# A change to a kernel

A Trainium2 kernel in raw Bass. Each change is traced through the code before it is run; then its result is given, and at the end why.

## The inputs

From the reference program:

~~~python
kernel_name = 'mk_flamingo_gated_d1_seqx_r4_c527e0'
~~~

The reference program's inputs, by name, type and shape:

~~~text
x: float32 [8, 112, 256]
ctx_1024: float32 [8, 375, 256]
g_xattn: float32 [1]
g_ffn: float32 [1]
L0_xattn_gamma_x: float32 [256]
L0_xattn_beta_x: float32 [256]
L0_xattn_gamma_l: float32 [256]
L0_xattn_beta_l: float32 [256]
L0_xattn_Wq: float32 [256, 512]
L0_xattn_Wkv: float32 [256, 1024]
L0_xattn_Wo: float32 [512, 256]
L0_ffn_Wg: float32 [256, 8]
L0_ffn_W1: float32 [8, 256, 1024]
L0_ffn_b1: float32 [8, 1024]
L0_ffn_W2: float32 [8, 1024, 256]
L0_ffn_b2: float32 [8, 256]
~~~

## The kernel

This version passes the check below. Parts that the changes do not touch are left out, as marked.

~~~python
from contextlib import ExitStack
import concourse.bass as bass
from concourse import mybir
from concourse.alu_op_type import AluOpType as ALU
F32 = mybir.dt.float32
F32R = mybir.dt.float32r
I32 = mybir.dt.int32
ACT = mybir.ActivationFunctionType
AX = mybir.AxisListType.X
B, M, D = 8, 112, 256
J = 375
H, DH = 8, 64
INNER = H * DH
E, FF = 8, 1024
P = 128
KD = D // P
JT, JR = 3, J // 3
# ... lines 18 to 22 left out
TOK = B * M
HALF = TOK // 2
FB = FF // P
# ... lines 26 to 29 left out
T = 2 * P
# ... lines 31 to 33 left out
XROWS = E * REGION + T
ROW = D + 2
# ... lines 36 to 38 left out
LATE = slice(B - 2, B)
class Tally:
    def __init__(self, sem, per):
        self.sem, self.per = sem, per
    def start(self, eng):
        eng.sem_inc(self.sem, self.per + 1)
    def at(self, t, p, n):
        return t * (2 * self.per) + (self.per * (p + 1) + 1 + n)
class Steps:
    def __init__(self, sem):
        self.sem, self.n = sem, 0
# ... lines 50 to 53 left out
class Router:
    def __init__(self, keep, sem):
        each = [M, B, E]
        self.eprob, self.left, self.rest, self.hit, self.key, self.first, self.second, self.pnorm, self.rank = (
            keep(n, each) for n in ("eprob", "left", "rest", "hit", "key", "first", "second", "pnorm", "rank"))
        self.red = keep("red", [M, 9, B])
        self.lower, self.ones = keep("lower", [M, M]), keep("ones", [M, M])
        self.base = keep("base", [M, E])
        self.slots = keep("slots", [M, 2, B], I32)
# ... lines 63 to 74 left out
    def pick_first(self, dve, logits, c, n):
        self.step(dve, dve.tensor_reduce(self.red[:, 0, c], logits, AX, ALU.max))
        dve.tensor_tensor(self.left[:, c], logits, self.over(0, c), ALU.subtract).then_inc(self.left_done, 1)
        self.largest(dve, logits, self.first, 0, c)
# ... lines 79 to 85 left out
    def weigh(self, dve, rows1, rows2, gates, c, n):
# ... lines 87 to 99 left out
        dve.tensor_scalar(rows1[:, c, D], red[:, 7, c], gates[0:M, 1:2], None, ALU.mult).then_inc(self.gated, 1)
        dve.tensor_scalar(rows2[:, c, D], red[:, 8, c], gates[0:M, 1:2], None, ALU.mult).then_inc(self.gated, 1)
# ... lines 102 to 108 left out
    def scatter(self, pool, rows_dram, rows1, rows2, b):
        for c, rows in enumerate((rows1, rows2)):
            pool.indirect_dma_start(out=rows_dram, out_offset=bass.IndirectOffsetOnAxis(
                ap=self.slots[:, c, b:b + 1], axis=0), in_=rows[:, b, :], in_offset=None) \
                .then_inc(self.scattered, 16)
def build_program(nc, x, ctx, g_xattn, g_ffn, gamma_x, beta_x, gamma_l, beta_l, wq, wkv, wo,
                  wg, w1, b1, w2, b2, rope, out):
    rows_dram = nc.dram_tensor("rows_scratch", [XROWS, ROW], F32).ap()
    acc_dram = nc.dram_tensor("acc_scratch", [TOK + T, D], F32).ap()
    with ExitStack() as whole:
        def keep(name, shape, dt=F32):
            return whole.enter_context(nc.sbuf_tensor(name, shape, dt))
        x_all = keep("x_all", [M, B, D])
        ident = keep("ident", [P, P])
        gates = keep("gates", [P, 2])
        neg_half = keep("neg_half", [P, B])
        ws, wn = keep("w_first", [P, 2, KD * FF]), keep("w_next", [P, 2, KD * FF])
        (w1s, w2s), (w1n, w2n) = ((w[:, 0].rearrange("p (k f) -> p k f", k=KD),
                                   w[:, 1].rearrange("p (f d) -> p f d", f=FB)) for w in (ws, wn))
        tokh, tokl = keep("tokh", [P, KD, TOK], F32R), keep("tokl", [P, KD, TOK], F32R)
        rows1 = keep("rows1", [M, B, ROW])
        x2 = rows1[:, :, 0:D]
        rows2 = keep("rows2", [M, B, ROW])
        blank = keep("blank", [P, 2, ROW])
        wide = keep("wide_h", [P, KD, FF], F32R), keep("wide_l", [P, KD, FF], F32R)
        deep = keep("deep_h", [P, FB, D], F32R), keep("deep_l", [P, FB, D], F32R)
        logit = keep("logit", [M, 2, E])
        def sem(name):
            return whole.enter_context(nc.semaphore(name))
# ... lines 138 to 149 stand in the diff
        def sb(name, shape, dt=F32):
# ... lines 151 to 158 stand in the diff
        wqh, wql = (w[:, 0:4, :].rearrange("p (k a) d -> p k (a d)", k=KD) for w in deep)
        wof = sb("wof", [P, HP, D])
        wg_t = sb("wg_t", [P, KD, E])
        tokf = sb("tokf", [P, 2, KD, M])
        affine = sb("affine", [P, 4, KD])
        rope_t = sb("rope_t", [JR, 2, JT, DH])
        krot = sb("krot", [JR, 2, INNER])
        kcos, ksin = krot[:, 0], krot[:, 1]
        affine_rows = krot[0:4 * KD, 0, 0:P]
        xn = x2
# ... lines 169 to 171 left out
        kall = wn[:].rearrange("p a f -> p (a f)")[:, 0:HP * TOK].rearrange("p (h m) -> p h m", h=HP)
        vall = ws[0:M].rearrange("p a f -> p (a f)").rearrange("p (b c) -> p b c", b=B)
# ... lines 174 to 191 left out
        tp, pk, pv, po = ps("tp"), ps("pk"), ps("pv"), ps("po")
# ... lines 193 to 200 left out
        turned, tokf_done, logit_done = sem("turned"), sem("tokf_done"), sem("logit_done")
# ... lines 202 to 214 left out
        ch_done, cl_done = tally("ch_done", 2), tally("cl_done", 2)
        kproj_done, vproj_done = tally("kproj_done", JT), tally("vproj_done", JT)
        kraw_done, rope_done = tally("kraw_done", JT), tally("rope_done", JT)
        krow_done, ktr_done = tally("krow_done", JT), tally("ktr_done", JT)
        keys_done, vals_done, lat_done = tally("keys_done", JT), tally("vals_done", JT), tally("lat_done", 3)
        score_done, max_done, exp_done = tally("score_done", H), tally("max_done", H), tally("exp_done", H)
        inv_done = tally("inv_done", H)
        ptr_done, probt_done = tally("ptr_done", H), tally("probt_done", H)
        av_done, out_done, heads_done = tally("av_done", HP), tally("out_done", HP), tally("heads_done", HP)
# ... lines 224 to 230 stand in the diff
        GROUP_BANKS = [pk, pv, sc[0], sc[1]]
        VALUES_BEHIND = (9, 10, 11, 12, 13, 15, 16, 17)
        def columns(g):
            return slice(g * HALF, (g + 1) * HALF)
        def turn_bank(b):
            return pk if b % 2 else tp
        LEAD = 10
        AHEAD = 15
        VALUES_AT = (2, 4, 6, 8)
# ... lines 240 to 275 left out
        def rotate(eng, t, p, j):
            eng.wait_ge(krow_done.sem, krow_done.at(t, p, j))
            eng.wait_ge(kraw_done.sem, kraw_done.at(t, p, j + 1))
            eng.tensor_tensor(kcos.rearrange("q (h c) -> q h c", h=H),
                              krow[:, j].rearrange("q (h c) -> q h c", h=H),
                              rope_t[:, 0, j:j + 1, :].broadcast_to([JR, H, DH]), ALU.mult)
            eng.tensor_tensor(
                ksin.rearrange("q (h s c) -> q h s c", h=H, s=2),
                krow[:, j].rearrange("q (h s c) -> q h s c", h=H, s=2)[:, :, ::-1, :],
                rope_t[:, 1, j:j + 1, :].rearrange("q a (s c) -> q a s c", s=2)
# ... lines 286 to 293 stand in the diff
            load_latents(0)
            load_latents(1)
            sp.dma_start(w2s[:, 0:4, :].rearrange("p (k a) d -> p k (a d)", k=KD),
                         wq.rearrange("(k p) n -> p k n", p=P)).then_inc(wq_loaded, 16)
            def load_context(t, p):
                sp.wait_ge(ctr_done.sem, ctr_done.at(t, p, -2))
                sp.dma_start(ctx_t[:, p], ctx[2 * t + p].rearrange("(a r) d -> r a d", a=JT)) \
                    .then_inc(ctx_loaded[p], 16)
            sp.dma_start(w1s[:, :, :], wkv.rearrange("(k p) n -> p k n", p=P)).then_inc(wkv_loaded, 16)
            load_context(0, 0)
            load_context(0, 1)
            sp.dma_start(wof[:], wo.rearrange("(k p) n -> p k n", p=P)).then_inc(wo_loaded, 16)
            with sp.Fori(1, B // 2) as t:
                load_context(t, 0)
                load_context(t, 1)
            sp.wait_ge(blank_set, 3)
            for n in range(2):
                sp.dma_start(rows_dram.rearrange("(a s p) c -> s p a c", s=2, p=P)[n],
                             blank[:, n:n + 1, :].broadcast_to([P, XROWS // T, ROW])).then_inc(filled, 16)
            sp.wait_ge(lat_done.sem, lat_done.at(B // 2 - 1, 1, 3))
# ... lines 314 to 321 stand in the diff
            pool.memset(neg_half[:], -0.5).then_inc(const_set, 1)
            pool.wait_ge(const_set, 2)
            pool.affine_select(out=ident[:], in_=ident[:], compare_op=ALU.not_equal, fill=1.0, base=0,
                               pattern=[[-1, P]], channel_multiplier=1).then_inc(ident_set, 1)
            def latent_rstd(g):
                c = slice(g * (B // 2), (g + 1) * (B // 2))
                pool.wait_ge(lmv_done, c.stop)
                pool.tensor_scalar(lvar[:, c], lmv[:, c, 1], 1.0 + EPS, EPS * EPS, ALU.mult, ALU.add) \
                    .then_inc(lvar_done, 1)
                pool.wait_ge(lvar_done, g + 1)
                pool.tensor_tensor(lrstd[:, c], lvar[:, c], neg_half[0:M, c], ALU.pow).then_inc(lrstd_done, 1)
            def set_tables():
# ... lines 334 to 343 left out
                for rows in (rows1, rows2):
                    pool.iota(rows[:, :, D + 1].bitcast(I32), pattern=[[M, B]], base=0, channel_multiplier=1) \
                        .then_inc(set_, 1)
            def latents(s):
                if s == 0:
                    pool.wait_ge(whi_done, 3)
                    pool.tensor_tensor(wkvl[:, :, INNER:], w1s[:, :, INNER:], wkvh[:, :, INNER:].bitcast(F32),
# ... lines 351 to 362 left out
            pool.tensor_tensor(deep[1][:, 0:4, :], w2s[:, 0:4, :], deep[0][:, 0:4, :].bitcast(F32),
                               ALU.subtract).then_inc(wql_done, 1)
            latent_rstd(1)
            pool.dma_start(rope_t[:], rope).then_inc(small_loaded, 16)
            for n, g in enumerate((g_xattn, g_ffn)):
                pool.dma_start(gates[:, n:n + 1], g.rearrange("(a b) -> a b", b=1).broadcast_to([P, 1])) \
                    .then_inc(small_loaded, 16)
            pool.dma_start(wg_t[:], wg.rearrange("(k p) e -> p k e", p=P)).then_inc(small_loaded, 16)
# ... lines 371 to 374 left out
            def prepare(t, p, s, first=False):
                if s == 0:
                    pool.wait_ge(cvar_done.sem, cvar_done.at(t, p, 2))
                    pool.tensor_tensor(crstd[:], cvar[:], neg_half[0:JR, 0:JT], ALU.pow).then_inc(crstd_done.sem, 1)
# ... lines 379 to 391 left out
            def output_rstd(t, p):
                pool.wait_ge(ovar_done.sem, ovar_done.at(t, p, 2))
                pool.tensor_tensor(orstd[:], ovar[:], neg_half[0:M, 0:1], ALU.pow).then_inc(orstd_done.sem, 1)
            def keep_x1(t, p):
                pool.wait_ge(x1_done.sem, x1_done.at(t, p, 1))
                pool.tensor_copy(x_all[:, bass.ds(2 * t + p, 1), :].rearrange("q a d -> q (a d)"), x1row[:]) \
# ... lines 398 to 402 left out
            def copy_rows(t, p):
                row = bass.ds(2 * t + p, 1)
                pool.wait_ge(x2_done.sem, x2_done.at(t, p, 1))
                pool.tensor_copy(rows2[:, row, 0:D].rearrange("q a d -> q (a d)"),
                                 x2[:, row, :].rearrange("q a d -> q (a d)")).then_inc(row_copied.sem, 1)
# ... lines 408 to 410 left out
            def scatter_rows(first, last):
                for b in range(first, last):
                    router.scatter(pool, rows_dram, rows1, rows2, b)
            def head(t, p, h, previous, following, after):
# ... lines 415 to 418 left out
                if h == H - 1 and not following:
                    pool.wait_ge(filled, 32)
                    pool.wait_ge(row_copied.sem, row_copied.at(t, p, 0))
                    pool.wait_ge(router.tables_set, 2 * E + 5)
                    pool.wait_ge(router.gated, 2)
                    pool.wait_ge(router.slots_done, 1)
                    scatter_rows(0, B - 3)
            def close(t, p):
                for h in range(H, END):
                    late_rstd(t, p, h, None)
                    late_copy(t, p, h, None)
# ... lines 430 to 437 stand in the diff
                act.wait_ge(ltr_done, g + 1)
                for k in range(KD):
                    act.activation(tokh[:, k, columns(g)], (sc, pt)[g][k][:, 0:HALF], ACT.Identity,
                                   scale=affine[:, 2, k:k + 1], bias=affine[:, 3, k:k + 1]).then_inc(lhigh_done, 1)
            def high_weights(c):
                act.wait_ge(wkv_loaded, 16)
                act.copy(wkvh[:, :, c], w1s[:, :, c]).then_inc(whi_done, 1)
            def keep_queries(g, a):
# ... lines 446 to 448 left out
            def latents(s):
                if s == 5:
                    act.wait_ge(small_loaded, 4 * 16)
                    act.activation(gates[:], gates[:], ACT.Tanh).then_inc(tanh_done, 1)
            for n, v in enumerate((gamma_x, beta_x, gamma_l, beta_l)):
# ... lines 454 to 456 left out
            act.copy(deep[0][:, 0:4, :], w2s[:, 0:4, :]).then_inc(whi_done, 1)
# ... lines 458 to 466 left out
            def split_context(t, p, n):
# ... lines 468 to 470 left out
                for k in range(KD):
                    last = act.activation(cf[:, PART[n], k, :], tp[:, 0:tiles * KD * JR]
                                          .rearrange("q (j k r) -> q j k r", j=tiles, k=KD)[:, :, k, :], ACT.Identity,
                                          scale=affine[:, 0, k:k + 1], bias=affine[:, 1, k:k + 1])
                last.then_inc(cf_done.sem, 1)
# ... lines 476 to 482 left out
            def keep_value(t, p, j):
                act.wait_ge(vproj_done.sem, vproj_done.at(t, p, j + 1))
                act.wait_ge(av_done.sem, av_done.at(t, p, -HP))
                act.copy(vals[0:JR, p, j], pv[0:JR, :]).then_inc(vals_done.sem, 1)
# ... lines 487 to 527 left out
            def high_out(t, p, a):
                act.wait_ge(av_done.sem, av_done.at(t, p, a + 1))
                act.wait_ge(wo_done.sem, wo_done.at(t, p, 0))
# ... lines 531 to 537 left out
            def head(t, p, h, previous, following, after):
# ... lines 539 to 549 left out
                if not following:
                    if h == 0:
                        act.wait_ge(w1_loaded[0], 16)
                        act.wait_ge(vproj_done.sem, vproj_done.at(t, p, JT))
                    if h in (0, 1):
                        act.copy(wide[0][:, h], w1s[:, h]).then_inc(w1h_done, 1)
                    if h == 3:
                        act.wait_ge(w2_loaded[0], 16)
                        act.copy(deep[0][:, 0:4, :], w2s[:, 0:4, :]).then_inc(w2h_done, 1)
# ... lines 559 to 567 left out
                        keep_turned(B - 2)
            def keep_turned(b):
                act.wait_ge(turned, b + 1)
                if b >= 2:
                    act.wait_ge(logit_done, b - 1)
                act.copy(tokf[:, b % 2], turn_bank(b)[:, 0:KD * M].rearrange("q (k m) -> q k m", k=KD)) \
                    .then_inc(tokf_done, 1)
            def close(t, p):
                for h in range(H, END):
# ... lines 577 to 584 stand in the diff
                c.start(dve)
            dve.memset(keys[:, :, :, JA:JP], 0.0).then_inc(pad_set, 1)
            dve.memset(prob[:, :, JA:PP], 0.0).then_inc(pad_set, 1)
            def latent_stats(g):
                dve.wait_ge(x_loaded[g], 16)
                half = range(g * (B // 2), (g + 1) * (B // 2))
                for b in half:
                    dve.bn_stats(lstat[:, b, :], x_all[:, b, :]).then_inc(lstat_done, 1)
                for b in half:
                    dve.wait_ge(lstat_done, b + 1)
                    dve.bn_aggr(lmv[:, b, :], lstat[:, b, :]).then_inc(lmv_done, 1)
            def latent_norm(g):
# ... lines 597 to 599 left out
                for b in half:
                    dve.tensor_scalar(xn[:, b, :], x_all[:, b, :], lmv[:, b, 0:1], lrstd[:, b:b + 1],
                                      ALU.subtract, ALU.mult).then_inc(lnorm_done, 1)
            def split_latents(g):
# ... lines 604 to 609 left out
                for k in range(KD):
                    dve.wait_ge(lfull_done, KD * g + k + 1)
                    dve.tensor_tensor(tokl[:, k, columns(g)], lf[k], tokh[:, k, columns(g)].bitcast(F32),
# ... lines 613 to 623 left out
            def latents(s):
                if s == 1:
                    dve.wait_ge(whi_done, 2)
                    dve.tensor_tensor(wkvl[:, :, 0:INNER], w1s[:, :, 0:INNER], wkvh[:, :, 0:INNER].bitcast(F32),
# ... lines 628 to 709 left out
            def output(t, p, part):
                row = bass.ds(2 * t + p, 1)
                if part == 0:
                    dve.wait_ge(wo_done.sem, wo_done.at(t, p, 1))
                    dve.wait_ge(x1_kept.sem, x1_kept.at(t, p, 0))
                    dve.scalar_tensor_tensor(x1row[:], po[0:M, 0:D], gates[0:M, 0:1],
                                             x_all[:, row, :].rearrange("q a d -> q (a d)"), ALU.mult, ALU.add) \
# ... lines 717 to 723 left out
                if part == 2:
                    dve.wait_ge(orstd_done.sem, orstd_done.at(t, p, 1))
                    dve.tensor_scalar(x2[:, row, :].rearrange("q a d -> q (a d)"), x1row[:],
# ... lines 727 to 733 left out
            def head(t, p, h, previous, following, after):
# ... lines 735 to 752 left out
                if not following:
                    if h in (1, 2):
                        dve.wait_ge(w1h_done, h)
                        dve.tensor_tensor(wide[1][:, h - 1], w1s[:, h - 1], wide[0][:, h - 1].bitcast(F32),
                                          ALU.subtract).then_inc(w1l_done, 1)
                    if h == 4:
                        dve.wait_ge(w2h_done, 1)
                        dve.tensor_tensor(deep[1][:, 0:4, :], w2s[:, 0:4, :], deep[0][:, 0:4, :].bitcast(F32),
                                          ALU.subtract).then_inc(w2l_done, 1)
                    if h == 3:
                        dve.wait_ge(router.tables_set, 2 * E + 5)
                        dve.wait_ge(logit_done, B - 2)
                        router.pick_first(dve, pv[0:M, 0:(B - 2) * E].rearrange("q (b e) -> q b e", e=E), EARLY, 0)
                    if h == 4:
                        router.pick_second(dve, EARLY, 0)
                    if h == 5:
                        router.weigh(dve, rows1, rows2, gates, EARLY, 0)
                    if h == 6:
                        router.place(dve, pv[0:M, B * E:(2 * B - 2) * E].rearrange("q (b e) -> q b e", e=E), EARLY, 0)
            def close(t, p):
                for h in range(H, END):
                    late_heads(t, p, h, None)
                    late_output(t, p, h, None)
# ... lines 776 to 783 stand in the diff
            def product(dst, terms):
                for n, (ah, al, bh, bl) in enumerate(terms):
                    pe.matmul(dst, ah, bh, start=n == 0, stop=False)
                    pe.matmul(dst, ah, bl, start=False, stop=False)
                    last = pe.matmul(dst, al, bh, start=False, stop=n == len(terms) - 1)
                return last
            pe.wait_ge(ident_set, 1)
            def turn_latents(g):
                half = range(g * (B // 2), (g + 1) * (B // 2))
                pe.wait_ge(lnorm_done, half.stop)
                for k in range(KD):
                    for n, b in enumerate(half):
                        last = pe.transpose((sc, pt)[g][k][:, n * M:(n + 1) * M], xn[:, b, k * P:(k + 1) * P],
                                            ident[0:M, 0:M])
                last.then_inc(ltr_done, 1)
            def latent_queries(g, a):
# ... lines 800 to 806 left out
                product(GROUP_BANKS[n % 4][:, 0:HALF],
                        [(wqh[:, k, c], wql[:, k, c], tokh[:, k, columns(g)], tokl[:, k, columns(g)])
                         for k in range(KD)]).then_inc(qgroup_done, 1)
            def latent_keys(g, a):
# ... lines 811 to 818 left out
                product(GROUP_BANKS[n % 4][:, 0:HALF],
                        [(wkvh[:, k, c], wkvl[:, k, c], tokh[:, k, columns(g)], tokl[:, k, columns(g)])
                         for k in range(KD)]).then_inc(kgroup_done, 1)
            def latent_values(b):
# ... lines 823 to 827 left out
                product(pt[b % 2][0:M, :], [(tokh[:, k, c], tokl[:, k, c], wkvh[:, k, INNER:], wkvl[:, k, INNER:])
# ... lines 829 to 842 left out
            pe.transpose(po[:, 0:4 * KD], affine_rows, ident[0:4 * KD, 0:4 * KD]).then_inc(affine_tr, 1)
# ... lines 844 to 848 left out
            def transpose_context(t, p, n):
# ... lines 850 to 854 left out
                for i, j in enumerate(range(PART[n].start, PART[n].stop)):
                    for k in range(KD):
                        last = pe.transpose(tp[:, (i * KD + k) * JR:(i * KD + k + 1) * JR],
                                            ctx_t[:, p, j, k * P:(k + 1) * P], ident[0:JR, 0:JR])
                last.then_inc(ctr_done.sem, 1)
# ... lines 860 to 867 left out
            def project_values(t, p, j):
                pe.wait_ge(vals_done.sem, vals_done.at(t, p, j))
                product(pv[0:JR, :], [(ch[:, j, k], cl[:, j, k], wkvh[:, k, INNER:], wkvl[:, k, INNER:])
                                      for k in range(KD)]).then_inc(vproj_done.sem, 1)
            def transpose_keys(t, p, j):
# ... lines 873 to 877 left out
                for a in range(HP):
                    last = pe.transpose(key_bank(j)[:, a * P:a * P + JR], krow[:, j, a * P:(a + 1) * P],
                                        ident[0:JR, 0:JR])
                last.then_inc(ktr_done.sem, 1)
# ... lines 882 to 913 left out
            def transpose_probs(t, p, h):
                pe.wait_ge(exp_done.sem, exp_done.at(t, p, h + 1))
                pe.wait_ge(probt_done.sem, probt_done.at(t, p, h - 1))
                for j in range(NT):
                    last = pe.transpose(pt[h % 2][0:JR, j * M:(j + 1) * M],
                                        prob[:, prob_at(h), j * JR:(j + 1) * JR], ident[0:M, 0:M])
                last.then_inc(ptr_done.sem, 1)
            def values(t, p, a):
# ... lines 922 to 934 left out
                for u in range(2):
                    r = slice(u * DH, (u + 1) * DH)
                    h = 2 * a + u
                    last = pe.matmul(po[r, M:2 * M], inv[:, p, h:h + 1].broadcast_to([M, DH]), ident[0:M, 0:M],
                                     start=True, stop=True, tile_position=(0, u * DH))
                last.then_inc(av_done.sem, 1)
# ... lines 941 to 948 left out
            def head(t, p, h, previous, following, after):
# ... lines 950 to 959 left out
                if not following:
                    if 1 <= h < 4:
                        logits(t, p, 2 * h - 2)
                        logits(t, p, 2 * h - 1)
# ... lines 964 to 970 left out
            def turn(t, p, b):
# ... lines 972 to 978 left out
                for k in range(KD):
                    last = pe.transpose(turn_bank(b)[:, k * M:(k + 1) * M], x2[:, b, k * P:(k + 1) * P],
                                        ident[0:M, 0:M])
                last.then_inc(turned, 1)
            def logits(t, p, b):
# ... lines 984 to 989 left out
                for k in range(KD):
                    last = pe.matmul(pv[0:M, b * E:(b + 1) * E], tokf[:, b % 2, k], wg_t[:, k],
                                     start=k == 0, stop=k == KD - 1)
                last.then_inc(logit_done, 1)
            def place_early():
                pe.wait_ge(router.hits_done, 1)
                n = B - 2
                dst = pv[0:M, B * E:(B + n) * E].rearrange("q (b e) -> q b e", e=E)
# ... lines 998 to 1004 left out
            def close(t, p):
                for h in range(H, END):
                    late_values(t, p, h, None)
                    late_projection(t, p, h, None)
                turn(t, p, B - 1)
                logits(t, p, B - 2)
                logits(t, p, B - 1)
            def project_output(t, p):
                pe.wait_ge(heads_done.sem, heads_done.at(t, p, HP))
                pe.wait_ge(wo_loaded, 16)
                for a in range(HP):
# ... lines 1016 to 1030 stand in the diff
        count, over, ends = sb("count", [1, E]), sb("over", [1, E]), sb("ends", [1, E])
        pairs8, past6, pasto = sb("pairs8", [1, E, E]), sb("past6", [1, EXTRA, E]), sb("pasto", [1, EXTRA, E])
        which, owner, begun = sb("which", [1, EXTRA]), sb("owner", [1, EXTRA]), sb("begun", [1, EXTRA])
        line, gap = sb("line", [1, EXTRA]), sb("gap", [1, EXTRA])
        plan = sb("plan", [1, 2, EXTRA], I32)
        b1rows = sb("b1rows", [E * FB, P])
        b1t = sb("b1t", [P, E * FB])
        b2x = sb("b2x", [B * E, B, D])
        w1h = wide[0], sb("w1h_odd", [P, KD, FF], F32R)
        w1l = wide[1], sb("w1l_odd", [P, KD, FF], F32R)
        w2h = deep[0], sb("w2h_odd", [P, FB, D], F32R)
        w2l = deep[1], sb("w2l_odd", [P, FB, D], F32R)
        raw1 = w1s, w1n, sb("w1_third", [P, KD, FF])
        raw2 = w2s, w2n, sb("w2_third", [P, FB, D])
# ... lines 1045 to 1049 left out
        pxt, py = ps("pxt"), [ps("py0"), ps("py1")]
        ph = [ps(f"ph{n}") for n in range(3)]
        pm = [ps("pm0"), ps("pm1")]
        small_loaded, b2_loaded = sem("esmall_loaded"), sem("b2_loaded")
        ptables_set, b2x_set, plan_done = sem("ptables_set"), sem("b2x_set"), sem("plan_done")
        ptr_done, pT_done, btr_done, b1t_done = (sem(n) for n in ("eptr_done", "pT_done", "btr_done", "b1t_done"))
        b2_done, b2_added, acc_set = sem("b2_done"), sem("b2_added"), sem("acc_set")
        xt_loaded = [sem(f"xt_loaded{n}") for n in range(3)]
        tr_done, th_done, tl_done = sem("tr_done"), sem("th_done"), sem("tl_done")
# ... lines 1059 to 1067 stand in the diff
                sp.dma_start(b2x[b * E:(b + 1) * E, b, :], b2).then_inc(b2_loaded, 16)
            def load_rows(i, at):
                if i == 0:
                    sp.wait_ge(router.scattered, 16 * 2 * B)
                if i >= 3:
                    sp.wait_ge(added, 32 * (i - 2))
                sp.dma_start(xt[i % 3][:], rows_dram[at, :].rearrange("(s p) c -> p s c", p=P)) \
                    .then_inc(xt_loaded[i % 3], 16)
            def load_weights(i, e1, e2):
                r = i % RING
                if i >= RING:
                    sp.wait_ge(w1l_done, 2 * (i - RING + 1))
                sp.dma_start(raw1[r][:], e1.rearrange("(k p) f -> p k f", p=P)).then_inc(w1_loaded[r], 16)
                if i >= RING:
                    sp.wait_ge(w2l_done, 2 * (i - RING + 1))
                sp.dma_start(raw2[r][:], e2.rearrange("(f p) d -> p f d", p=P)).then_inc(w2_loaded[r], 16)
            def load_expert(i):
                if i < E:
                    load_weights(i, w1[i], w2[i])
                    return
                if i == E:
                    sp.wait_ge(plan_done, 2)
                e = sp.value_load(plan[0:1, 0, i - E:i - E + 1], min_val=0, max_val=E - 1)
                load_weights(i, w1[bass.ds(e, 1)].rearrange("a k f -> (a k) f"),
                             w2[bass.ds(e, 1)].rearrange("a f d -> (a f) d"))
            def load_tile(i):
# ... lines 1094 to 1096 left out
                at = sp.value_load(plan[0:1, 1, i - E:i - E + 1], min_val=0, max_val=XROWS - T)
                load_rows(i, bass.ds(at, T))
            load_expert(2)
            load_rows(0, slice(0, T))
            load_rows(1, slice(REGION, REGION + T))
            sp.wait_ge(b2_added, B // 2)
            sp.dma_start(acc_dram[0:TOK, :].rearrange("(b m) d -> m b d", b=B), x_all[:]).then_inc(acc_set, 16)
            for i in range(2, TILES):
                if i + 1 < TILES:
                    load_expert(i + 1)
                load_tile(i)
            sp.wait_ge(added, 32 * TILES)
# ... lines 1109 to 1116 stand in the diff
            pool.memset(b2x[:], 0.0).then_inc(b2x_set, 1)
            pool.wait_ge(ptables_set, E + 1)
            pool.affine_select(out=upto[:], in_=upto[:], compare_op=ALU.is_ge, fill=0.0, base=0,
                               pattern=[[1, E], [-1, E]], channel_multiplier=0).then_inc(ptables_set, 1)
            for i in range(EXTRA):
                pool.memset(turn6[:, i, :], float(i)).then_inc(ptables_set, 1)
                pool.memset(at6[:, i:i + 1], float(T * (i + 1))).then_inc(ptables_set, 1)
            pool.wait_ge(router.gated, 4)
            pool.wait_ge(router.slots_done, 2)
            for b in range(B - 2, B):
                router.scatter(pool, rows_dram, rows1, rows2, b)
            def add(i):
                pool.wait_ge(y0_done, i + 1)
                pool.wait_ge(y1_done, i + 1)
                if i == 0:
                    pool.wait_ge(acc_set, 16)
                else:
                    pool.wait_ge(added, 32 * i)
                for n in range(2):
                    pool.indirect_dma_start(out=acc_dram, out_offset=bass.IndirectOffsetOnAxis(
                        ap=xt[i % 3][:, n, D + 1:D + 2].bitcast(I32), axis=0), in_=yv[:, i % 2, n, :],
# ... lines 1138 to 1145 stand in the diff
            act.wait_ge(b1t_done, 1)
            def gelu(i, g, owner_of):
                n = i * GRP + g
                act.wait_ge(up_done, n + 1)
                if n >= 3:
                    act.wait_ge(hl_done, n - 2)
                for u in range(2):
                    f = 2 * g + u
                    col = slice(i * FB + f, i * FB + f + 1) if i < E else bass.ds(owner_of * FB + f, 1)
                    last = act.activation(hf[:, n % 3, u], ph[n % 3][:, u * T:(u + 1) * T], ACT.Gelu,
                                          bias=b1t[:, col])
                last.then_inc(gelu_done, 1)
            def high_up(i, k):
                if k == 0:
                    act.wait_ge(w1_loaded[i % RING], 16 * (i // RING + 1))
                    if i >= 2:
                        act.wait_ge(up_done, GRP * (i - 1))
                act.copy(w1h[i % 2][:, k], raw1[i % RING][:, k]).then_inc(w1h_done, 1)
            def high_down(i, n):
                if n == 0:
                    act.wait_ge(w2_loaded[i % RING], 16 * (i // RING + 1))
# ... lines 1167 to 1169 left out
                act.copy(w2h[i % 2][:, c], raw2[i % RING][:, c]).then_inc(w2h_done, 1)
# ... lines 1171 to 1182 left out
            for i in range(TILES):
# ... lines 1184 to 1192 left out
                if i:
                    out_rows(i - 1)
                if i + 1 < TILES:
                    high_up(i + 1, 1)
                gelu(i, 2, owner_of)
                if i + 1 < TILES:
                    high_rows(i + 1)
                    high_down(i + 1, 0)
                gelu(i, 3, owner_of)
# ... lines 1202 to 1209 stand in the diff
            router.pick_second(dve, LATE, 1)
            router.weigh(dve, rows1, rows2, gates, LATE, 1)
            router.place(dve, pm[1][0:M, 0:2 * E].rearrange("q (b e) -> q b e", e=E), LATE, 1)
            dve.wait_ge(btr_done, 1)
            dve.tensor_copy(b1t[:], pm[0][:, 0:E * FB]).then_inc(b1t_done, 1)
            dve.wait_ge(ptables_set, E + 2 + 2 * EXTRA)
            step(dve.tensor_tensor(count[:], pm[1][0:1, 2 * E:3 * E], base8[:], ALU.subtract))
            step(dve.tensor_scalar(over[:], count[:], float(T), None, ALU.is_gt))
            for n in (2, 3):
                step(dve.scalar_tensor_tensor(over[:], count[:], float(n * T), over[:], ALU.is_gt, ALU.add))
            over_all = over[:].rearrange("q (a e) -> q a e", a=1)
            step(dve.tensor_tensor(pairs8[:], upto[:], over_all.broadcast_to([1, E, E]), ALU.mult))
# ... lines 1222 to 1234 left out
            dve.wait_ge(w2h_done, 2)
            dve.tensor_tensor(w2l[0][:, GRP:], w2s[:, GRP:], w2h[0][:, GRP:].bitcast(F32), ALU.subtract) \
                .then_inc(w2l_done, 1)
            dve.wait_ge(ptr_done, 1)
            dve.tensor_copy(pT[:], pm[0][0:E * B, 0:M]).then_inc(pT_done, 1)
            for n in range(B // 2):
                dve.wait_ge(b2_done, n + 1)
                pair = x_all[:, 2 * n:2 * n + 2].rearrange("q b d -> q (b d)")
                dve.scalar_tensor_tensor(pair, pm[n % 2][0:M, :], gates[0:M, 1:2], pair, ALU.mult, ALU.add) \
# ... lines 1244 to 1258 left out
            def low_up(i, k):
                dve.wait_ge(w1h_done, KD * i + k + 1)
                dve.tensor_tensor(w1l[i % 2][:, k], raw1[i % RING][:, k], w1h[i % 2][:, k].bitcast(F32),
                                  ALU.subtract).then_inc(w1l_done, 1)
            def low_down(i, n):
                c = slice(n * GRP, (n + 1) * GRP)
                dve.wait_ge(w2h_done, 2 * i + n + 1)
                dve.tensor_tensor(w2l[i % 2][:, c], raw2[i % RING][:, c], w2h[i % 2][:, c].bitcast(F32),
                                  ALU.subtract).then_inc(w2l_done, 1)
# ... lines 1268 to 1274 left out
            for i in range(TILES):
# ... lines 1276 to 1279 left out
                if i:
                    out_rows(i - 1)
                if i + 1 < TILES:
                    low_up(i + 1, 1)
                split_hidden(i, 2)
                if i + 1 < TILES:
                    low_rows(i + 1)
                    low_down(i + 1, 0)
                split_hidden(i, 3)
# ... lines 1289 to 1296 stand in the diff
            hit = router.hit
            pe.matmul(sums, router.ones[:], router.base[:].rearrange("q (a e) -> q a e", a=1).broadcast_to([M, 3, E]),
                      start=True, stop=False)
            for b in range(B - 2):
                pe.matmul(sums, router.ones[:], hit[:, b:b + 1].broadcast_to([M, 3, E]), start=False, stop=False)
            pe.wait_ge(router.hits_done, 2)
            for b in range(B - 2, B):
                pe.matmul(sums[:, b - B + 3:3], router.ones[:], hit[:, b:b + 1].broadcast_to([M, B - b, E]),
                          start=False, stop=False)
            pe.matmul(sums[:, 0:2], router.lower[:], hit[:, LATE], start=False, stop=True) \
# ... lines 1307 to 1309 left out
            pe.transpose(pm[0][0:E * B, 0:M], router.pnorm[:].rearrange("q b e -> q (b e)"), ident[0:M, 0:M]) \
# ... lines 1311 to 1319 left out
            def turn_rows(i):
# ... lines 1321 to 1323 left out
                for k in range(KD):
                    for n in range(2):
                        c = k * T + n * P
                        last = pe.transpose(pxt[:, c:c + P], xt[i % 3][:, n, k * P:(k + 1) * P], ident[:])
                last.then_inc(tr_done, 1)
            def up(i, g):
                n = i * GRP + g
                if g == 0:
                    pe.wait_ge(w1l_done, KD * (i + 1))
# ... lines 1333 to 1336 left out
                for u in range(2):
                    dst = ph[n % 3][:, u * T:(u + 1) * T]
                    c = slice((2 * g + u) * P, (2 * g + u + 1) * P)
                    for k in range(KD):
                        pe.matmul(dst, w1h[p][:, k, c], th[:, p, k], start=k == 0, stop=False)
                        pe.matmul(dst, w1h[p][:, k, c], tl[:, p, k], start=False, stop=False)
                        last = pe.matmul(dst, w1l[p][:, k, c], th[:, p, k], start=False, stop=k == KD - 1)
                last.then_inc(up_done, 1)
            def down(i, g):
# ... lines 1346 to 1349 left out
                if g % 2 == 0:
                    pe.wait_ge(w2l_done, 2 * i + g // 2 + 1)
                pe.wait_ge(hl_done, n + 1)
                p = i % 2
                for u in range(2):
                    f = 2 * g + u
                    for s in range(2):
# ... lines 1357 to 1360 left out
                        last = pe.matmul(dst, hl[:, n % 3, u, c], w2h[p][:, f], start=False, stop=f == FB - 1)
                last.then_inc(down_done, 1)
            turn_rows(0)
            for i in range(TILES):
                up(i, 0)
                if i:
                    down(i - 1, 2)
                up(i, 1)
                if i:
                    down(i - 1, 3)
                up(i, 2)
                if i + 1 < TILES:
                    turn_rows(i + 1)
                down(i, 0)
                up(i, 3)
# ... lines 1376 to 1381 stand in the diff
    cos = np.cos(np.concatenate([theta, theta], axis=1))
    sin = np.sin(np.concatenate([-theta, theta], axis=1))
    t = np.stack([cos, sin]).reshape(2, JT, JR, DH).transpose(2, 0, 1, 3)
    return np.ascontiguousarray(t, dtype=np.float32)
_INS = ["x", "ctx_1024", "g_xattn", "g_ffn", "L0_xattn_gamma_x", "L0_xattn_beta_x", "L0_xattn_gamma_l",
        "L0_xattn_beta_l", "L0_xattn_Wq", "L0_xattn_Wkv", "L0_xattn_Wo", "L0_ffn_Wg", "L0_ffn_W1", "L0_ffn_b1",
        "L0_ffn_W2", "L0_ffn_b2"]
def kernel(**inputs):
    import numpy as np
# ... lines 1391 to 1394 left out
    arrays["rope"] = rope_table(np)
# ... lines 1396 to 1401 left out
~~~

## The check

Each version is built for the chip and then run in the instruction-level simulator with its race detector on. The run must end, and the outputs must be finite and agree with the reference within bounds. A version can fail by a data race, a semaphore race, a deadlock, NaN or inf, wrong values, a read of memory that it has not written, or a refusal by the build. The simulator fills memory that was never written with NaN and refuses most reads of bytes that still belong to an earlier tile.

## Change 1, to the kernel above

~~~diff
--- before.py
+++ after.py
@@ -138,12 +138,33 @@
         weights = {n: sem(n) for n in ("w1h_done", "w1l_done", "w2h_done", "w2l_done", "filled")}
         router = Router(keep, sem)
         weights |= {n: [sem(f"{n}{r}") for r in range(RING)] for n in ("w1_loaded", "w2_loaded")}
-        attention(nc, x, ctx, g_xattn, g_ffn, gamma_x, beta_x, gamma_l, beta_l, wq, wkv, wo, rope,
+        of_attention = attention(nc, sem, x, ctx, g_xattn, g_ffn, gamma_x, beta_x, gamma_l, beta_l, wq, wkv, wo, rope,
                   wg, w1, w2, x_all, x2, tokh, tokl, ident, gates, neg_half, ws, wn, w1s, w2s, w1n, w2n, wide, deep, logit,
                   rows_dram, blank, rows1, rows2, router, **weights)
-        experts(nc, w1, b1, w2, b2, out, rows_dram, acc_dram, x_all, rows1, rows2, router, ident, gates, w1s, w2s, w1n, w2n, wide, deep,
+        of_experts = experts(nc, sem, w1, b1, w2, b2, out, rows_dram, acc_dram, x_all, rows1, rows2, router, ident, gates, w1s, w2s, w1n, w2n, wide, deep,
                 logit, **weights)
-def attention(nc, x, ctx, g_xattn, g_ffn, gamma_x, beta_x, gamma_l, beta_l, wq, wkv, wo, rope,
+        block = whole.enter_context(nc.Block())
+        @block.sync
+        def _(sp):
+            of_attention[0](sp)
+            of_experts[0](sp)
+        @block.gpsimd
+        def _(pool):
+            of_attention[1](pool)
+            of_experts[1](pool)
+        @block.scalar
+        def _(act):
+            of_attention[2](act)
+            of_experts[2](act)
+        @block.vector
+        def _(dve):
+            of_attention[3](dve)
+            of_experts[3](dve)
+        @block.tensor
+        def _(pe):
+            of_attention[4](pe)
+            of_experts[4](pe)
+def attention(nc, sem, x, ctx, g_xattn, g_ffn, gamma_x, beta_x, gamma_l, beta_l, wq, wkv, wo, rope,
               wg, w1, w2, x_all, x2, tokh, tokl, ident, gates, neg_half, ws, wn, w1s, w2s, w1n, w2n, wide, deep, logit,
               rows_dram, blank, rows1, rows2, router, w1_loaded, w2_loaded, w1h_done, w1l_done, w2h_done, w2l_done, filled):
     with ExitStack() as st:
@@ -151,8 +172,6 @@
             return st.enter_context(nc.sbuf_tensor(name, shape, dt))
         def ps(name):
             return st.enter_context(nc.psum_tensor(name, [P, 512], F32))
-        def sem(name):
-            return st.enter_context(nc.semaphore(name))
         def tally(name, per):
             return Tally(sem(name), per)
         wkvh, wkvl = wide
@@ -224,7 +243,6 @@
         wo_done, x1_done = tally("wo_done", 1), tally("x1_done", 1)
         ostat_done, oparts_done, ovar_done = tally("ostat_done", 1), tally("oparts_done", 3), tally("ovar_done", 2)
         orstd_done, x2_done = tally("orstd_done", 1), tally("x2_done", 1)
-        block = st.enter_context(nc.Block())
         PART = [slice(0, 2), slice(2, JT)]
         def key_bank(n):
             return pk if n == JT - 1 else tp
@@ -286,8 +304,7 @@
                 .broadcast_to([JR, H, 2, DH // 2]), ALU.mult).then_inc(rope_done.sem, 1)
             eng.wait_ge(rope_done.sem, rope_done.at(t, p, j + 1))
             eng.tensor_tensor(krow[:, j], kcos, ksin, ALU.add).then_inc(krow_done.sem, 1)
-        @block.sync
-        def _(sp):
+        def sync(sp):
             def load_latents(g):
                 part = slice(g * (B // 2), (g + 1) * (B // 2))
                 sp.dma_start(x_all[:, part], x[part].rearrange("b m d -> m b d")).then_inc(x_loaded[g], 16)
@@ -314,8 +331,7 @@
             for e, (to1, to2) in enumerate(((w1s, w2s), (w1n, w2n))):
                 sp.dma_start(to1[:], w1[e].rearrange("(k p) f -> p k f", p=P)).then_inc(w1_loaded[e], 16)
                 sp.dma_start(to2[:], w2[e].rearrange("(f p) d -> p f d", p=P)).then_inc(w2_loaded[e], 16)
-        @block.gpsimd
-        def _(pool):
+        def gpsimd(pool):
             for c in (crstd_done, cl_done, rope_done, krow_done, orstd_done, row_copied, x1_kept):
                 c.start(pool)
             pool.memset(ident[:], 0.0).then_inc(const_set, 1)
@@ -430,8 +446,7 @@
                     if h == OUTPUT_AT[1]:
                         scatter_rows(B - 3, B - 2)
             frame(pool, prepare, latents, lambda t, p: None, head, close)
-        @block.scalar
-        def _(act):
+        def scalar(act):
             for c in (cf_done, ch_done, kraw_done, keys_done, vals_done, exp_done, probt_done, out_done):
                 c.start(act)
             def high_latents(g):
@@ -577,8 +592,7 @@
                     late_high_out(t, p, h, None)
                 keep_turned(B - 1)
             frame(act, prepare, latents, begin, head, close)
-        @block.vector
-        def _(dve):
+        def vector(dve):
             for c in (cstat_done, cparts_done, cvar_done, cnorm_done,
                       max_done, inv_done, heads_done, x1_done, ostat_done, oparts_done, ovar_done,
                       x2_done, lat_done):
@@ -776,8 +790,7 @@
                 dve.wait_ge(logit_done, B)
                 dve.tensor_copy(logit[:], pv[0:M, (B - 2) * E:B * E].rearrange("q (b e) -> q b e", e=E))
             frame(dve, prepare, latents, begin, head, close)
-        @block.tensor
-        def _(pe):
+        def tensor(pe):
             for c in (ctr_done, kproj_done, vproj_done, ktr_done, score_done,
                       ptr_done, av_done, wo_done):
                 c.start(pe)
@@ -1016,15 +1029,14 @@
                     last = pe.matmul(po[0:M, 0:D], heads[:, a], wof[:, a], start=a == 0, stop=a == HP - 1)
                 last.then_inc(wo_done.sem, 1)
             frame(pe, prepare, latents, begin, head, close)
-def experts(nc, w1, b1, w2, b2, out, rows_dram, acc_dram, x_all, rows1, rows2, router, ident, gates, w1s, w2s, w1n, w2n, wide, deep,
+        return sync, gpsimd, scalar, vector, tensor
+def experts(nc, sem, w1, b1, w2, b2, out, rows_dram, acc_dram, x_all, rows1, rows2, router, ident, gates, w1s, w2s, w1n, w2n, wide, deep,
             logit, w1_loaded, w2_loaded, w1h_done, w1l_done, w2h_done, w2l_done, filled):
     with ExitStack() as st:
         def sb(name, shape, dt=F32):
             return st.enter_context(nc.sbuf_tensor(name, shape, dt))
         def ps(name):
             return st.enter_context(nc.psum_tensor(name, [P, 512], F32))
-        def sem(name):
-            return st.enter_context(nc.semaphore(name))
         pT = sb("pT", [E * B, M])
         base8 = sb("base8", [1, E])
         upto, turn6, at6 = sb("upto", [1, E, E]), sb("turn6", [1, EXTRA, E]), sb("at6", [1, EXTRA])
@@ -1059,9 +1071,7 @@
         up_done, gelu_done, hh_done, hl_done, down_done = (
             sem(n) for n in ("up_done", "gelu_done", "hh_done", "hl_done", "down_done"))
         y0_done, y1_done, added, stored = sem("y0_done"), sem("y1_done"), sem("added"), sem("stored")
-        block = st.enter_context(nc.Block())
-        @block.sync
-        def _(sp):
+        def sync(sp):
             sp.dma_start(b1rows[:], b1.rearrange("e (f p) -> (e f) p", p=P)).then_inc(small_loaded, 16)
             sp.wait_ge(b2x_set, 1)
             for b in range(B):
@@ -1109,8 +1119,7 @@
             sp.dma_start(out.rearrange("b m d -> (b m) d").rearrange("(p a) d -> p (a d)", p=P),
                          acc_dram[0:TOK, :].rearrange("(p a) d -> p (a d)", p=P)).then_inc(stored, 16)
             sp.wait_ge(stored, 16)
-        @block.gpsimd
-        def _(pool):
+        def gpsimd(pool):
             for e in range(E):
                 pool.memset(base8[:, e:e + 1], float(e * REGION)).then_inc(ptables_set, 1)
             pool.memset(upto[:], 1.0).then_inc(ptables_set, 1)
@@ -1138,8 +1147,7 @@
                         in_offset=None, compute_op=ALU.add).then_inc(added, 16)
             for i in range(TILES):
                 add(i)
-        @block.scalar
-        def _(act):
+        def scalar(act):
             act.wait_ge(router.left_done, 2)
             act.activation(router.eprob[:, LATE], router.left[:, LATE], ACT.Exp).then_inc(router.rexp_done, 1)
             act.copy(w2h[0][:, GRP:], w2s[:, GRP:]).then_inc(w2h_done, 1)
@@ -1202,8 +1210,7 @@
                 if i + 1 < TILES:
                     high_down(i + 1, 1)
             out_rows(TILES - 1)
-        @block.vector
-        def _(dve):
+        def vector(dve):
             def step(ins):
                 router.step(dve, ins)
             router.pick_first(dve, logit[:], LATE, 1)
@@ -1289,8 +1296,7 @@
                 if i + 1 < TILES:
                     low_down(i + 1, 1)
             out_rows(TILES - 1)
-        @block.tensor
-        def _(pe):
+        def tensor(pe):
             pe.wait_ge(small_loaded, 16)
             pe.transpose(pm[0][:, 0:E * FB], b1rows[:], ident[0:E * FB, 0:E * FB]).then_inc(btr_done, 1)
             sums = pm[1][0:M, 0:3 * E].rearrange("q (b e) -> q b e", e=E)
@@ -1376,6 +1382,7 @@
                 down(i, 1)
             down(TILES - 1, 2)
             down(TILES - 1, 3)
+        return sync, gpsimd, scalar, vector, tensor
 def rope_table(np):
     inv_freq = 1.0 / 10000.0 ** (np.arange(0, DH, 2, dtype=np.float32) / np.float32(DH))
     theta = np.arange(J, dtype=np.float32)[:, None] * inv_freq.astype(np.float32)[None, :]
~~~

### Trace

1. Hunks in diff order.
 - `build_program`: both functions now receive `nc, sem` and return five closures. One `nc.Block()` on `whole` runs `of_attention[k]` and then `of_experts[k]` on each engine.
 - `attention`: the local `sem` is removed, so its semaphores live on `whole`. `block = st.enter_context(nc.Block())` is removed. The five `@block.x` bodies become plain functions, returned outside the `with`.
 - `experts`: the same edits.
 - `sb` and `ps` in both functions still allocate on the local `st`. No shape, wait or increment in an engine body changes.

2. Closure binding. `return sync, gpsimd, scalar, vector, tensor` sits at the indentation of `with ExitStack() as st`, so `st` has closed when the closures are traced. They hold handles such as `wof`, `tokf` and `ctx_t`, whose addresses were assigned at entry. Both functions bind their own `sync` to `tensor`, and the tuple indices 0 to 4 match sync, gpsimd, scalar, vector, tensor. Does a name get mixed? `ptr_done` in `experts` is a local for `eptr_done`, and `small_loaded` is a local for `esmall_loaded`. Each is captured in its own function, so the binding is sound.

3. Semaphores. Formerly the attention semaphores were released before `experts` took its own. Now all are held together. The Trainium skill gives 256 per core. The printed attention tallies and plain ones, those of `experts`, `weights` and the router appear to total well under 256, though some lists are left out. Holding them separately also means that no expert semaphore inherits an attention count. The sharing of `w1h_done`, `w2_loaded` and the like existed before and keeps the same counts. No fault is visible here.

4. SBUF lifetime. `attention`'s `st` closes inside the call, so its `sb` space is free when `experts` allocates. Does `experts` land on the same bytes? Both start just after the tensors kept on `whole`. The first visible `sb` in attention is `wof`, [128, HP, 256]; with INNER = 512 and 128 rows each, HP = 4, so 4096 bytes per partition. Then `wg_t` takes 2·8·4 = 64, `tokf` 2·2·112·4 = 1792, `affine` 32, `rope_t` 1536 and `krot` 4096. In `experts`, `pT` takes 448, `base8` 32, `upto` 256, `turn6` 192, `at6` 24, the three counters 96, `pairs8` 256, `past6` and `pasto` 384, then 72, 48 and 48, which makes 1856. `b1rows` takes 512 at about 1856 to 2368. `b1t` takes 256, to 2624, and `b2x` 8·256·4 = 8192, to about 10816. With the same starting point, `b1rows` lies inside `wof`, and `b2x` covers the rest of `wof`, `wg_t`, `tokf`, `affine`, `rope_t` and part or all of `krot`. Padding shifts the numbers, but not the fact that the two sets share the region.

5. What ordered the two sets before? Two separate blocks: every attention engine finished its body before expert bodies began. That boundary is the only thing removed with the first `nc.Block()`. Inside the combined block an engine goes from its attention body straight into its expert body, and cross-engine order comes only from semaphores.

6. Sync queue at the seam. The last attention waits are `sp.wait_ge(blank_set, 3)` and `sp.wait_ge(lat_done.sem, lat_done.at(B // 2 - 1, 1, 3))`. Four weight DMAs follow, into `w1s, w2s, w1n, w2n`. The next instruction is now `sp.dma_start(b1rows[:], ...)`, with no wait. How early is that? ScalarE in the last sample's `head`, at h == 0, does `act.wait_ge(w1_loaded[0], 16)`, and at h == 3 `act.wait_ge(w2_loaded[0], 16)`. So `lat_done` has reached its last count by the start of the last sample's heads, and the loads behind it are issued by then. The `b1rows` DMA is therefore issued without waiting for those heads to finish.

7. Reader on the other side. PE's `project_output(t, p)` waits `heads_done.at(t, p, HP)`, then runs `pe.matmul(po[0:M, 0:D], heads[:, a], wof[:, a], ...)` for a = 0..3. For t = 3, p = 1 this comes after all four pairs of heads. The DMA write to partitions 0..63 of `b1rows`, in the bytes of `wof[:, 1]` and `wof[:, 2]`, has no semaphore relation to those reads. `lat_done` is a VectorE count reached before them, and `b1rows` is issued with no wait on `wo_done`. The write and the reads are unordered.

8. Pool queue at the seam. Its attention `close` ends with copies and the scatter of rows up to B - 3. Then come `pool.memset(base8[:, e:e + 1], ...)`, `pool.memset(upto[:], 1.0)` and `pool.memset(b2x[:], 0.0)`, none with a wait. PE's `close` still has `turn(t, p, B - 1)`, `logits(t, p, B - 2)` and `logits(t, p, B - 1)`, which read `tokf[:, b % 2, k]` and `wg_t[:, k]`. ScalarE's `keep_turned(B - 1)` writes `tokf` as well. `b2x` covers those bytes on partitions 0..63. Pool's last visible dependence, `x2_done` for the last row, is satisfied before `turned` reaches B. This is a second unordered pair, close in time.

9. PSUM at the seam. Both phases use all eight banks: `tp, pk, pv, po`, `sc` and `pt` pairs against `pxt`, `py`, `ph`, `pm`. PE enters `pe.wait_ge(small_loaded, 16)` after its own attention work and writes `pm[0]` by transpose. VectorE's `logit` copy reads `pv` after `logit_done` reaches B. Which bank `pm[0]` shares depends on allocation lines left out, so this stays a possible further conflict.

10. Could it stop instead? Every expert wait is fed as before. `b2x_set` comes from Pool earlier in its body, `router.left_done` from VectorE, and `router.scattered` from Pool after `gated` 4 and `slots_done` 2. No new cycle appears.

11. Weighing. The certain fault is the missing boundary over reused SBUF: `b1rows` and `b2x` writes against attention's `wof`, `tokf` and `wg_t` reads. Corrupted output values may follow, but the race detector meets the unordered accesses first. A refusal of released handles by the builder is not supported by any printed line. The forecast is a data race.

Verdict before the run: it fails with a data race (chance of passing: 4 in 100).

### Result

The version failed with a data race.

~~~text
RaceCondition: Single-core race (core 0)
WRITE(b1rows) without proper synchronization with prior op READ(wof) which is PE instruction #1077, but this WRITE is only synchronized with PE instructions through #1065. The current op is SDMA packets on HWDGE queue of SP (qSPDynamicHW) engines 0,1,2,3,4,5,6,7,8,9,10,11,12,13,14,15 (#19 on engine 0).
Prior Instruction I-5094 :  PE Matmult out=[dt.float32@po_set:[[512, 112], [1, 256]]] in=[dt.float32@wof_set+256:[[1024, 128], [1, 256]], dt.float32@heads_set+112:[[448, 128], [1, 112]]] start_tensor_calc=False stop_tensor_calc=False tile_size=(128, 128) tile_position=(0, 0) 
Current Instruction I-98 :  SP DMACopy out=[dt.float32@b1rows_set:[[128, 64], [1, 128]]] in=[dt.float32@in_L0_ffn_b1_set:[[128, 64], [1, 128]]] queue=qSPDynamicHW mode=Copy oob_is_err=True cce_op=AluOpType.bypass single_packet=False ant_dge_precooked=False  update:S[esmall_loaded]+=16
~~~

## Why change 1 failed

Another version passed the same check. Against the failing version (the hunks that bear on the fault; 3 others are left out):

~~~diff
--- before.py
+++ after.py
@@ -132,17 +132,16 @@
         blank = keep("blank", [P, 2, ROW])
         wide = keep("wide_h", [P, KD, FF], F32R), keep("wide_l", [P, KD, FF], F32R)
         deep = keep("deep_h", [P, FB, D], F32R), keep("deep_l", [P, FB, D], F32R)
-        logit = keep("logit", [M, 2, E])
         def sem(name):
             return whole.enter_context(nc.semaphore(name))
         weights = {n: sem(n) for n in ("w1h_done", "w1l_done", "w2h_done", "w2l_done", "filled")}
         router = Router(keep, sem)
         weights |= {n: [sem(f"{n}{r}") for r in range(RING)] for n in ("w1_loaded", "w2_loaded")}
-        of_attention = attention(nc, sem, x, ctx, g_xattn, g_ffn, gamma_x, beta_x, gamma_l, beta_l, wq, wkv, wo, rope,
-                  wg, w1, w2, x_all, x2, tokh, tokl, ident, gates, neg_half, ws, wn, w1s, w2s, w1n, w2n, wide, deep, logit,
+        of_attention, over_at = attention(nc, sem, x, ctx, g_xattn, g_ffn, gamma_x, beta_x, gamma_l, beta_l, wq, wkv, wo, rope,
+                  wg, w1, w2, x_all, x2, tokh, tokl, ident, gates, neg_half, ws, wn, w1s, w2s, w1n, w2n, wide, deep,
                   rows_dram, blank, rows1, rows2, router, **weights)
-        of_experts = experts(nc, sem, w1, b1, w2, b2, out, rows_dram, acc_dram, x_all, rows1, rows2, router, ident, gates, w1s, w2s, w1n, w2n, wide, deep,
-                logit, **weights)
+        of_experts = experts(nc, sem, over_at, w1, b1, w2, b2, out, rows_dram, acc_dram, x_all, rows1, rows2, router, ident, gates, w1s, w2s, w1n, w2n, wide, deep,
+                **weights)
         block = whole.enter_context(nc.Block())
         @block.sync
         def _(sp):
@@ -1029,9 +1028,11 @@
                     last = pe.matmul(po[0:M, 0:D], heads[:, a], wof[:, a], start=a == 0, stop=a == HP - 1)
                 last.then_inc(wo_done.sem, 1)
             frame(pe, prepare, latents, begin, head, close)
-        return sync, gpsimd, scalar, vector, tensor
-def experts(nc, sem, w1, b1, w2, b2, out, rows_dram, acc_dram, x_all, rows1, rows2, router, ident, gates, w1s, w2s, w1n, w2n, wide, deep,
-            logit, w1_loaded, w2_loaded, w1h_done, w1l_done, w2h_done, w2l_done, filled):
+        last = B // 2 - 1, 1
+        over_at = dict(projected=(wo_done.sem, wo_done.at(*last, 1)), logits=(logit_done, B))
+        return (sync, gpsimd, scalar, vector, tensor), over_at
+def experts(nc, sem, over_at, w1, b1, w2, b2, out, rows_dram, acc_dram, x_all, rows1, rows2, router, ident, gates, w1s, w2s, w1n, w2n, wide, deep,
+            w1_loaded, w2_loaded, w1h_done, w1l_done, w2h_done, w2l_done, filled):
     with ExitStack() as st:
         def sb(name, shape, dt=F32):
             return st.enter_context(nc.sbuf_tensor(name, shape, dt))
@@ -1072,6 +1073,7 @@
             sem(n) for n in ("up_done", "gelu_done", "hh_done", "hl_done", "down_done"))
         y0_done, y1_done, added, stored = sem("y0_done"), sem("y1_done"), sem("added"), sem("stored")
         def sync(sp):
+            sp.wait_ge(*over_at["projected"])
             sp.dma_start(b1rows[:], b1.rearrange("e (f p) -> (e f) p", p=P)).then_inc(small_loaded, 16)
             sp.wait_ge(b2x_set, 1)
             for b in range(B):
@@ -1123,6 +1125,7 @@
             for e in range(E):
                 pool.memset(base8[:, e:e + 1], float(e * REGION)).then_inc(ptables_set, 1)
             pool.memset(upto[:], 1.0).then_inc(ptables_set, 1)
+            pool.wait_ge(*over_at["logits"])
             pool.memset(b2x[:], 0.0).then_inc(b2x_set, 1)
             pool.wait_ge(ptables_set, E + 1)
             pool.affine_select(out=upto[:], in_=upto[:], compare_op=ALU.is_ge, fill=0.0, base=0,
~~~

The single `nc.Block()` removed the boundary that kept every expert body behind every attention body. `attention`'s stack still closes before `experts` allocates, so `b1rows` takes bytes that `wof` held. After `lat_done.at(B // 2 - 1, 1, 3)` the sync queue issues four weight loads. It then reaches `sp.dma_start(b1rows[:], ...)` with no wait on PE's last `project_output`.

The message names `b1rows` and `wof`. The DMA (I-98) writes `b1rows`, while the matmul I-5094 reads `wof_set+256`, which is `wof[:, 1]`. That read is PE #1077, and the write is ordered only behind PE through #1065.

The repair passes out `wo_done.at(*last, 1)`, and `sp.wait_ge(*over_at["projected"])` stands before the load. `last.then_inc(wo_done.sem, 1)` sits on the final projection matmul, so the wait covers all four reads of `wof`. This is a cure. `pool.wait_ge(*over_at["logits"])` does the same for `b2x` against the logits' reads, likely `tokf` and `wg_t`. No run shows that pair.

The deciding rule is from the Trainium skill's architecture overview: engines synchronize only through semaphores, and unsynced access to the same memory is a real hazard. A chip would be harmed too: the load can replace rows of `wof` before the last projection (not run).

The trace in hindsight. The forecast was right. Steps 1 and 2 misplace `return sync, gpsimd, scalar, vector, tensor`: it is indented like `def sync(sp)`, inside the `with`, and `st` closes as the function returns, so their conclusion that the stack is closed before tracing still holds. Steps 4 to 7 decided it: recounted without padding, 1856 bytes precede `b1rows`, which ends at 2368, while `wof[:, 1]` spans 1024 to 2047, the slice in the message. Those sums take EXTRA as 6, a constant that is left out. Step 11 lumps "`b1rows` and `b2x` writes against attention's `wof`, `tokf` and `wg_t` reads"; by step 4's layout `b1rows` meets only `wof`, and Pool's `x2_done` wait likely already puts `b2x` behind the projection. Step 8's second fault is closed in the passing version by the wait on `logit_done`. Step 3 rested on left-out lists; the build reached simulation, so semaphores sufficed. Step 9 rested on left-out bank order, and the message does not settle it.

To carry over. When two blocks are merged into one, list the scratch tensors whose bytes the second part reuses from the first. For each first write there, find a semaphore wait, or a drain or barrier, that puts it behind the last reads and writes of those bytes by every other engine and, off TensorE, by its own, starting with DMA queues that run ahead.
